# A change to a kernel

A Trainium2 kernel in raw Bass. Each change is traced through the code before it is run; then its result is given, and at the end why.

## The inputs

From the reference program:

~~~python
kernel_name = 'mk_decoder_postln_d2_seqx_r4_9b6bd0'
~~~

The reference program's inputs, by name, type and shape:

~~~text
x: float32 [16, 112, 1024]
ctx_1024: float32 [16, 375, 256]
mask_SxS2_ff0: float32 [112, 375]
L0_attn_mask: int32 [1024, 1024]
L0_attn_weight: float32 [1024, 1024]
L0_attn_bias: float32 [1024]
L0_ffn_Wq: float32 [64, 1024]
L0_ffn_Wr: float32 [48, 64]
L0_ffn_aux_keys: float32 [256, 64]
L0_ffn_aux_values: float32 [256, 1024]
L0_ffn_Wvd: float32 [64, 1024]
L0_ffn_Wvu: float32 [1024, 64]
L0_ffn_Wu1: float32 [256, 1024]
L0_ffn_bu1: float32 [256]
L0_ffn_Wu2: float32 [1, 256]
L0_ffn_bu2: float32 [1]
L0_ffn_gate_w1: float32 []
L0_ffn_gate_bias: float32 []
L0_ffn_log_rel: float32 [256]
L1_attn_weight_qkv: float32 [6144, 1024]
L1_attn_weight_proj: float32 [1024, 4096]
L1_ffn_A_w: float32 [512, 1024]
L1_ffn_B_w: float32 [1024, 512]
L1_ffn_Wq_w: float32 [16, 1024]
L1_ffn_keys: float32 [64, 16]
~~~

## The kernel

This version passes the check below. Parts that the changes do not touch are left out, as marked.

~~~python
from contextlib import ExitStack
import numpy as np
import concourse.bass as bass
from concourse import mybir
F32 = mybir.dt.float32
F32R = mybir.dt.float32r
I32 = mybir.dt.int32
ALU = mybir.AluOpType
ACT = mybir.ActivationFunctionType
AX = mybir.AxisListType
P = 128
B, S, D = 16, 112, 1024
T, C = 375, 256
KT = D // P
HD = 32
NG, NR = 8, 4
NH = NG * NR
TC, TJ = 125, 3
TP = T + 1
EPS = 1e-5
BOT, SLOTS, UH = 64, 256, 256
ROW = 1096
COL_Z, COL_LEARNED, COL_VAR = D, D + BOT, D + BOT + 1
NE, RANK = 64, 8
BN = NE * RANK
# ... lines 26 to 29 left out
    def next(self, sem, n=1):
        total = self.counts.get(sem.name, (sem, 0))[1] + n
        self.counts[sem.name] = (sem, total)
        return total
# ... lines 34 to 39 left out
def token_stage(nc, layer, io, sem):
    first = layer == 0
    with ExitStack() as ctx:
        def sb(name, shape, dt=F32):
            return ctx.enter_context(nc.sbuf_tensor(f"L{layer}_{name}", shape, dt))
        def s(name):
            return sem(f"L{layer}_{name}")
        wide = ctx.enter_context(nc.psum_tensor(f"L{layer}_wide", [P, 2, 512], F32))
        scores = ctx.enter_context(nc.psum_tensor(f"L{layer}_scores", [P, 3, 512], F32))
        turned = ctx.enter_context(nc.psum_tensor(f"L{layer}_turned", [P, 2, 512], F32))
        spare = ctx.enter_context(nc.psum_tensor(f"L{layer}_spare", [P, 512], F32))
        ident = sb("ident", [P, P])
        nmask = sb("nmask", [P, T])
        xcur = sb("xcur", [P, D])
        xnew = sb("xnew", [P, D])
        row = sb("row", [P, 1 if first else 2, D])
        attn = sb("attn", [P, D])
        tT_hi = sb("tT_hi", [P, KT, S], F32R)
        tT_lo = sb("tT_lo", [P, KT, S], F32R)
        qT_hi = sb("qT_hi", [P, KT, S], F32R)
        qT_lo = sb("qT_lo", [P, KT, S], F32R)
# ... lines 61 to 67 stand in the diff
        least = sb("least", [P, NH])
        rsum = sb("rsum", [P, NH])
        rinv = sb("rinv", [P, NH])
# ... lines 71 to 75 left out
        ld_x, ld_xt, ld_c, ld_xc, x_free, xt_free = s("ld_x"), s("ld_xt"), s("ld_c"), s("ld_xc"), s("x_free"), s("xt_free")
        ld_kq, ld_v, k_free, v_free = ([s(f"{n}{h}") for h in range(2)] for n in ("ld_kq", "ld_v", "k_free", "v_free"))
        q_stored, qT_free = s("q_stored"), s("qT_free")
        x_hi_ok, split_x, xb_ok, lin_ok, lin_read = s("x_hi_ok"), s("split_x"), s("xb_ok"), s("lin_ok"), s("lin_read")
        c_hi_ok, c_lo_ok, c_stored, x_ok = s("c_hi_ok"), s("c_lo_ok"), s("c_stored"), s("x_ok")
        turn_ok, q_hi_ok, q_lo_ok, q_read = s("turn"), s("q_hi"), s("q_lo"), s("q_read")
        turn2_ok, hi2_ok, lo2_ok = s("turn2"), s("hi2"), s("lo2")
        score_ok, least_ok, prob_ok = s("score"), s("least"), s("prob")
# ... lines 84 to 88 left out
        if first:
            gate_h_ok, gate_h_read, gelu_arg_ok, least_pen_ok = s("gate_h_ok"), s("gate_h_read"), s("gelu_arg_ok"), s("least_pen_ok")
            qaug_ok = s("qaug_ok")
# ... lines 92 to 98 stand in the diff
            w0_hi, w0_lo = sb("w0_hi", [P, KT, D], F32R), sb("w0_lo", [P, KT, D], F32R)
            xt = sb("xt", [P, KT, S])
            x_hi, x_lo = sb("x_hi", [P, KT, S], F32R), sb("x_lo", [P, KT, S], F32R)
            xb = sb("xb", [P, D])
            bias = sb("bias", [P, D])
            wu_hi, wu_lo = sb("wu_hi", [P, KT, UH], F32R), sb("wu_lo", [P, KT, UH], F32R)
            wq_hi, wq_lo = sb("wq_hi", [P, KT, BOT], F32R), sb("wq_lo", [P, KT, BOT], F32R)
            route = sb("route", [BOT + 1, 2 * SLOTS])
            u_val = sb("u_val", [P, 2, BOT])
            bu1, wu2, bu2 = sb("bu1", [P, UH]), sb("wu2", [P, UH]), sb("bu2", [P, 1])
            qaug = sb("qaug", [BOT + 1, S])
# ... lines 110 to 116 left out
            ua, ub, uc = sb("ua", [P, UH]), sb("ub", [P, UH]), sb("uc", [P, UH])
        else:
            bottleneck_ok, egate_ok, gatedT_ok, gated_ok, out_ok = (s("bottleneck_ok"), s("egate_ok"), s("gatedT_ok"), s("gated_ok"), s("out_ok"))
            out_read, sc_read = s("out_read"), s("sc_read")
            res_ok, rscore_ok, top_ok, z_hi_ok, z_lo_ok = (s("res_ok"), s("rscore_ok"), s("top_ok"), s("z_hi_ok"), s("z_lo_ok"))
            a_hi, a_lo = sb("a_hi", [P, KT, BN], F32R), sb("a_lo", [P, KT, BN], F32R)
            r_hi, r_lo = sb("r_hi", [P, KT, NE], F32R), sb("r_lo", [P, KT, NE], F32R)
            b_hi, b_lo = sb("b_hi", [P, 4, D], F32R), sb("b_lo", [P, 4, D], F32R)
            sc = sb("sc", [P, NE])
            sc1, sc2 = sb("sc1", [P, NE]), sb("sc2", [P, NE])
            top8, top16 = sb("top8", [P, 8]), sb("top16", [P, 8])
            egate = sb("egate", [P, NE])
            sel = sb("sel", [P, NE])
            sm = sb("sm", [P, 4])
            zg = sb("zg", [P, BN])
            z_hi, z_lo = sb("z_hi", [P, 4, S], F32R), sb("z_lo", [P, 4, S], F32R)
            res = sb("res", [P, D])
        once = ExitStack()
        def tmp(name, shape, dt=F32):
            return once.enter_context(nc.sbuf_tensor(f"L{layer}_once_{name}", shape, dt))
# ... lines 137 to 197 left out
        def _(pe):
            pe.wait_ge(small_in, 16 * len(small))
            if first:
# ... lines 201 to 209 left out
                pe.matmul(scores[0:BOT, 2, 0:SLOTS], wr[:], rkT[:], start=True, stop=True).then_inc(prep_pe, 1)
# ... lines 211 to 216 left out
        def _(dve):
# ... lines 218 to 222 left out
            def constants():
                dve.wait_ge(small_in, 16 * len(small))
                v.tensor_scalar(nmask[0:S, :], nmask[0:S, :], -1.0, None, ALU.mult)
                if first:
                    v.memset(qaug[BOT:BOT + 1, :], 1.0)
                    v.tensor_scalar(route[0:BOT, SLOTS:2 * SLOTS], keysT[:], BOT ** -0.5, None, ALU.mult)
                    dve.wait_ge(prep_pe, 1)
                    v.tensor_copy(rkT[:], wide[0:48, 1, 0:SLOTS]).then_inc(prep_dve, 1)
                    v.tensor_scalar(bm[:], wide[:, 0, 0:KT * 32].rearrange("p (k n) -> p k n", k=KT), 0.0, None, ALU.is_gt)
                    for j in range(2):
                        v.tensor_copy(u_val[:, j, :], scores[:, j, 0:BOT])
                    dve.wait_ge(prep_pe, 2)
                    v.tensor_scalar(route[0:BOT, 0:SLOTS], scores[0:BOT, 2, 0:SLOTS], 48 ** -0.5, None, ALU.mult)
                else:
                    dve.wait_ge(prep_pe, 1)
                    psum = wide[:, 0, :].rearrange("p (k e) -> p k e", k=KT)
                    v.tensor_copy(r_hi[:], psum)
                    dve.drain()
                    v.tensor_tensor(r_lo[:], psum, r_hi[:].bitcast(F32), ALU.subtract)
                dve.drain()
            split = 0
            for i in range(len(part_of) + 1):
# ... lines 245 to 249 left out
                if what == "sum":
                    v.tensor_reduce(part_of[i][3], chunk(i).rearrange("p (n j) -> p n j", j=32), AX.X, ALU.add).then_inc(chunk_done, 1)
# ... lines 252 to 254 left out
                if i >= 1 and part_of[i - 1][2] != "sum":
                    split += 1
                    dve.wait_ge(chunk_hi, split)
                    v.tensor_tensor(part_of[i - 1][4], chunk(i - 1), part_of[i - 1][3].bitcast(F32), ALU.subtract).then_inc(chunk_done, 1)
        once.close()
        def live(t):
# ... lines 261 to 273 stand in the diff
            ks, qs = io["ks"], io["qs"]
            def load_keys(nb, h):
                for copy in range(2):
                    for part in range(2):
                        rows = slice(2 * HD * copy + HD * part, 2 * HD * copy + HD * part + HD)
                        sp.dma_start(krep[rows, 4 * h:4 * h + 4, :].bitcast(F32),
# ... lines 280 to 283 left out
            def store_queries(w, nb, h):
                sp.wait_ge(q_lo_ok, w.next(q_lo_ok))
                for part, src in ((0, qT_hi), (1, qT_lo)):
                    sp.dma_start(qs[nb, part, h],
                                 src[:, 4 * h:4 * h + 4, :].rearrange("p g s -> p (g s)").bitcast(F32)).then_inc(q_stored, 16)
            def load_queries(nb, h):
                for part in range(2):
                    for copy in range(2):
                        rows = slice(2 * HD * part + HD * copy, 2 * HD * part + HD * copy + HD)
                        sp.dma_start(qrep[rows, h].rearrange("p r g s -> p r (g s)").bitcast(F32),
# ... lines 294 to 308 stand in the diff
                    sp.wait_ge(c_lo_ok, w.next(c_lo_ok))
                    for part, src in ((0, c_hi), (1, c_lo)):
                        for h in range(2):
# ... lines 312 to 314 left out
                if not first and on(2):
                    if on(1):
                        sp.wait_ge(x_free, w.next(x_free))
                    sp.dma_start(xnew[0:S, :], io["x4"][t + 2]).then_inc(ld_x, 16)
# ... lines 319 to 322 left out
                if first and on(-2):
                    sp.wait_ge(z_row_ok, w.next(z_row_ok))
                    sp.dma_start(io["rows"][t - 2][:, D:D + BOT + 2], z_row[0:S, :]).then_inc(z_stored, 16)
# ... lines 326 to 344 left out
                if first and on(2):
                    sp.wait_ge(x_free, w.next(x_free))
                    sp.dma_start(io["x1"][t + 2], xnew[0:S, :]).then_inc(x1_stored, 16)
                if on(1):
# ... lines 349 to 356 stand in the diff
            p = nc.gpsimd
            def root(w, i):
                pool.wait_ge(var_ok[i], w.next(var_ok[i]))
                p.tensor_scalar(veps[0:S, i:i + 1], mv[0:S, 2 * i + 1:2 * i + 2], EPS, None, ALU.add)
                pool.drain()
                p.tensor_tensor(rstd[0:S, i:i + 1], veps[0:S, i:i + 1], half[0:S], ALU.pow).then_inc(rstd_ok[i], 1)
            def residual(w, gq):
                cols = slice(512 * gq, 512 * gq + 512)
                pool.wait_ge(attn_out, w.next(attn_out))
                p.tensor_tensor(attn[0:S, cols], attn[0:S, cols], xcur[0:S, cols], ALU.add).then_inc(sum_ok, 1)
                if gq == 1:
                    pool.drain().then_inc(sum_done, 1)
            def add_bias(h):
                cols = slice(512 * h, 512 * h + 512)
                p.tensor_tensor(xb[0:S, cols], xb[0:S, cols], bias[0:S, cols], ALU.add).then_inc(xb_ok, 1)
            def body(t, w, on):
                if first and on(-2):
# ... lines 374 to 376 left out
                    p.tensor_scalar(ub[0:S, :], ub[0:S, :], 0.044715, 1.0, ALU.mult, ALU.add)
                    pool.drain()
                    p.tensor_tensor(ub[0:S, :], ub[0:S, :], ua[0:S, :], ALU.mult).then_inc(gelu_arg_ok, 1)
# ... lines 380 to 388 stand in the diff
                    pool.drain()
                    p.tensor_tensor(uc[0:S, :], uc[0:S, :], ua[0:S, :], ALU.mult).then_inc(gelu_ok, 1)
                if on(-1):
# ... lines 392 to 403 stand in the diff
        def moments(i):
            nc.vector.drain()
            nc.vector.bn_aggr(mv[0:S, 2 * i:2 * i + 2], st[0:S, 12 * i:12 * i + 12]).then_inc(var_ok[i], 1)
        def normed(dst, src, i, signal):
            nc.vector.tensor_scalar(dst[0:S, 0:D], src[0:S, 0:D], mv[0:S, 2 * i:2 * i + 1], rstd[0:S, i:i + 1],
                                    ALU.subtract, ALU.mult).then_inc(signal, 1)
        @block.tensor
        def _(pe):
            def turn_half(bank, src, h):
                for j in range(4):
                    k = 4 * h + j
                    mm = pe.transpose(bank[:, S * j:S * j + S], src[0:S, P * k:P * k + P], ident[0:S, 0:S])
                return mm
            def products(out, left, right, cols, kt, start, stop):
                n = 0
                for k in range(kt):
                    for a, c in split_passes(left[0], left[1], right[0], right[1]):
                        if start <= n < stop:
                            mm = pe.matmul(out, a[:, k, :], c[:, k, cols], start=(n == 0), stop=(n == 3 * kt - 1))
                        n += 1
                return mm
            def score(w, n):
                u, gi = divmod(n, 4)
                gq, r = divmod(u, NR)
                if n % 16 == 0:
                    pe.wait_ge(ld_kq[gq], w.next(ld_kq[gq], 16 * 8))
                pe.matmul(scores[0:S, n % 3, 0:TP], qrep[:, gq, r, gi, :], krep[:, 4 * gq + gi, :],
                          start=True, stop=True).then_inc(score_ok, 1)
            def turn(m):
                for j in range(TJ):
                    mm = pe.transpose(turned[0:TC, m % 2, S * j:S * j + S],
                                      probs[0:S, m % 4, TC * j:TC * j + TC], ident[0:S, 0:S])
# ... lines 436 to 438 left out
            def pv(w, u):
                gq, r = divmod(u, NR)
                if r == 0:
                    pe.wait_ge(ld_v[gq], w.next(ld_v[gq], 16))
                for j in range(TJ):
                    for gi in range(4):
                        g = 4 * gq + gi
                        mm = pe.matmul(wide[HD * gi:HD * gi + HD, gq, S * r:S * r + S],
                                       val[:, j, HD * g:HD * g + HD], probsT[:, (4 * u + gi) % 8, j, :],
                                       start=(j == 0), stop=(j == TJ - 1))
                if r == NR - 1:
                    mm.then_inc((pv_s, pv_v)[gq], 1)
            def heads_turned(w, n, on):
                this, last = on(0), on(-1)
# ... lines 453 to 468 stand in the diff
                pe.wait_ge(oT_done, w.next(oT_done))
                for j in range(4):
                    mm = pe.transpose(wide[0:S, gq, P * j:P * j + P], oT[:, 4 * gq + j, :], ident[:, :])
                    if j == 0:
                        mm.then_inc(v_free[gq], 1)
                mm.then_inc(attn_ok, 1)
            def banks(w, n, on):
# ... lines 476 to 478 left out
                    pe.wait_ge(attn_read, w.next(attn_read))
                if n == 24 and on(0):
# ... lines 481 to 496 stand in the diff
                    if n == step and on(lag):
                        if h == 1:
                            pe.wait_ge(q_read, w.next(q_read))
                        elif first:
                            pe.wait_ge(x_ok, w.next(x_ok))
                        else:
                            pe.wait_ge(ld_x, w.next(ld_x, 16))
                        turn_half(wide[:, 0, :], xnew, h).then_inc(turn_ok, 1)
            def tokens_turned(t, half, bank):
                turn_half(bank, row[:, (t - 1) % ROWS, :], half).then_inc(turn2_ok, 1)
# ... lines 507 to 515 stand in the diff
                        mm.then_inc(slotT_ok, 1)
                if on(-1):
                    if n == 16:
                        pe.wait_ge(x2_ok, w.next(x2_ok))
                        tokens_turned(t, 0, spare)
# ... lines 521 to 533 stand in the diff
                for j in range(2):
                    mm = pe.matmul(turned[0:S, Z_HEAD % 2, TJ * S:TJ * S + BOT], wT[:, j, :], u_val[:, j, :],
# ... lines 536 to 576 stand in the diff
            def body(t, w, on):
                for n in range(NH):
# ... lines 579 to 590 stand in the diff
                    queries(w, n, on)
                    weighted(w, n, on)
            turns(pe, body)
        @block.scalar
        def _(act):
            def heads(w, n, on):
                m = (n - 4) % NH
                if (on(0) if n >= 4 else on(-1)) and m % 3:
                    act.wait_ge(turned_s, w.next(turned_s))
                    nc.scalar.copy(probsT[:, m % 8, :, :],
                                   turned[0:TC, m % 2, 0:TJ * S].rearrange("p (j s) -> p j s", s=S)).then_inc(copied_s, 1)
# ... lines 602 to 614 stand in the diff
                        if h == 0 and on(lag - 1):
                            act.wait_ge(qT_free, w.next(qT_free))
                        nc.scalar.copy(qT_hi[:, 4 * h:4 * h + 4, :],
                                       wide[:, 0, 0:4 * S].rearrange("p (k s) -> p k s", s=S)).then_inc(q_hi_ok, 1)
# ... lines 619 to 631 stand in the diff
            def slot_ffn(w, n, on):
                if on(-2) and n == 7:
                    act.wait_ge(least_pen_ok, w.next(least_pen_ok))
                    nc.scalar.activation(slot_w[0:S, :], pen[0:S, :], ACT.Exp, bias=sm[0:S, 1:2], scale=1.0,
                                         accum_out=sm[0:S, 2:3]).then_inc(slot_exp_ok, 1)
# ... lines 637 to 663 stand in the diff
                        routed_ffn(w, n, on)
            turns(act, body)
# ... lines 666 to 672 stand in the diff
                    dve.wait_ge(z_stored, w.next(z_stored, 16))
                    v.tensor_copy(z_row[0:S, 0:BOT], turned[0:S, m % 2, TJ * S:TJ * S + BOT])
                if (on(0) if n >= 4 else on(-1)) and m % 3 == 0:
                    dve.wait_ge(turned_v, w.next(turned_v))
# ... lines 677 to 685 stand in the diff
                dve.wait_ge(attn_ok, w.next(attn_ok))
                v.tensor_tensor(
                    attn[0:S, 512 * gq:512 * gq + 512].rearrange("p (gi r d) -> p r gi d", gi=4, r=NR),
                    wide[0:S, gq, :].rearrange("p (r gi d) -> p r gi d", r=NR, gi=4),
                    rinv[0:S, 16 * gq:16 * gq + 16].rearrange("p (r gi) -> p r gi", r=NR)
                    .unsqueeze(3).broadcast_to([S, NR, 4, HD]), ALU.mult).then_inc(attn_read, 1)
                dve.drain().then_inc(attn_out, 1)
            def tokens(t, w, n, on):
                if on(-1) and n == 6:
                    dve.wait_ge(pv_v, w.next(pv_v))
                    v.tensor_copy(oT[:, 4:8, :], wide[:, 1, 0:4 * S].rearrange("p (u s) -> p u s", s=S)).then_inc(oT_v, 1)
# ... lines 697 to 701 left out
                if on(-1) and n == 12:
                    dve.wait_ge(sum_ok, w.next(sum_ok))
                    stats(attn, 1, 1)
                    moments(1)
                if on(-1) and n == 14:
# ... lines 707 to 709 left out
                    normed(row[:, (t - 1) % ROWS, :], attn, 1, x2_ok)
                    if first:
# ... lines 712 to 718 stand in the diff
                if on(0) and n == 19:
                    dve.wait_ge(ld_xc, w.next(ld_xc, 16))
# ... lines 721 to 724 left out
                    weigh(w, 0)
                if on(0) and n == 28:
# ... lines 727 to 733 stand in the diff
                if on(-2) and n == 4:
                    dve.wait_ge(ra_ok, w.next(ra_ok))
# ... lines 736 to 738 left out
                if on(-2) and n == 5:
# ... lines 740 to 742 left out
                    v.tensor_scalar(left[0:S, :], left[0:S, :], HUGE, -HUGE, ALU.mult, ALU.add)
                if on(-2) and n == 6:
                    dve.drain()
                    v.tensor_tensor_reduce(out=pen[0:S, :], in0=ra[0:S, SLOTS:2 * SLOTS], in1=left[0:S, :], scale=1.0,
                                           scalar=-HUGE, op0=ALU.add, op1=ALU.max, accum_out=sm[0:S, 0:1])
# ... lines 748 to 754 left out
                if on(-2) and n == 10:
# ... lines 756 to 758 left out
                    v.tensor_reduce(sm[0:S, 3:4], uc[0:S, :], AX.X, ALU.add)
                    v.tensor_scalar(sm[0:S, 2:3], mv[0:S, 3:4], rstd[0:S, 1:2], rstd[0:S, 1:2], ALU.mult, ALU.mult)
                if on(-2) and n == Z_HEAD + 4:
                    dve.drain()
                    v.tensor_tensor(z_row[0:S, BOT:BOT + 1], sm[0:S, 3:4], bu2[0:S, :], ALU.add)
                    v.tensor_copy(z_row[0:S, BOT + 1:BOT + 2], sm[0:S, 2:3])
                    dve.drain().then_inc(z_row_ok, 1)
            def routed_ffn(t, w, n, on):
                if on(-1) and n == 23:
                    dve.wait_ge(rscore_ok, w.next(rscore_ok))
                    v.tensor_copy(sc[0:S, :], wide[0:S, 1, 0:NE]).then_inc(sc_read, 1)
# ... lines 770 to 785 left out
                if on(-1) and n == 27:
                    dve.drain()
                    v.tensor_reduce(sm[0:S, 2:3], sel[0:S, :], AX.X, ALU.add)
                    dve.drain()
                    v.reciprocal(sm[0:S, 2:3], sm[0:S, 2:3])
# ... lines 791 to 814 stand in the diff
                        moments(2)
                if on(-2) and n == 20:
# ... lines 817 to 834 stand in the diff
                    normed(xnew, xb, 0, x_ok)
                    dve.drain().then_inc(x_free, 1)
            def queries(w, n, on):
                for h, (step, lag) in enumerate(Q_LO):
                    if n == step and on(lag):
                        dve.wait_ge(q_hi_ok, w.next(q_hi_ok))
                        v.tensor_tensor(qT_lo[:, 4 * h:4 * h + 4, :], wide[:, 0, 0:4 * S].rearrange("p (k s) -> p k s", s=S),
                                        qT_hi[:, 4 * h:4 * h + 4, :].bitcast(F32), ALU.subtract).then_inc(q_read, 1)
                        dve.drain().then_inc(q_lo_ok, 1)
                        if h == 1 and not first:
                            dve.sem_inc(x_free, 1)
                if first and on(1) and n == 7:
                    dve.wait_ge(c_hi_ok, w.next(c_hi_ok))
                    v.scalar_tensor_tensor(out=c_lo[:, :, 0:T], in0=craw[:], scalar=-float(HD) ** -0.5,
# ... lines 849 to 855 stand in the diff
                        if on(2):
                            linear(w, n, on)
# ... lines 858 to 867 left out
def self_attention(nc, io, sem):
    NBLK = S // 8
    NC = NBLK // 2
    TH = NC * P
# ... lines 872 to 875 left out
    CHUNKS = (slice(0, 512), slice(512, TH))
# ... lines 877 to 912 left out
    with ExitStack() as ctx:
        def sb(name, shape, dt=F32):
            return ctx.enter_context(nc.sbuf_tensor(f"sa_{name}", shape, dt))
        def s(name):
            return sem(f"sa_{name}")
        feat = ctx.enter_context(nc.psum_tensor("sa_feat", [P, 2, 2, 512], F32))
        score = ctx.enter_context(nc.psum_tensor("sa_score", [P, 512], F32))
# ... lines 920 to 928 left out
        x_hi, x_lo = sb("x_hi", [P, KT, TH], F32R), sb("x_lo", [P, KT, TH], F32R)
# ... lines 930 to 948 left out
        ld_x = [s(f"ld_x{j}") for j in range(4)]
# ... lines 950 to 962 left out
        def _(sp):
# ... lines 964 to 985 left out
            def reload_tokens():
                sp.wait_ge(part_stored, 32 * NC)
                for i, t in enumerate(CHUNKS):
                    sp.wait_ge(feat_ok, feat_count(NKV - 1, UNITS - 1, i))
                    for j in range(2):
                        k = slice(4 * j, 4 * j + 4)
                        for dst, src in ((x_hi, io["xt_hi"]), (x_lo, io["xt_lo"])):
                            sp.dma_start(dst[:, k, t].bitcast(F32), src[:, k, t]).then_inc(ld_x[2 * i + j], 16)
# ... lines 994 to 1000 left out
            sp.dma_start(z[:], blocks[:, :, D:D + BOT]).then_inc(ld_z, 16)
            for h in range(2):
                sp.dma_start(wvu[BOT * h:BOT * h + BOT, :], io["wvuT"]).then_inc(ld_wvu, 16)
# ... lines 1004 to 1030 left out
        def _(pool):
# ... lines 1032 to 1040 left out
            for i, (G, u, j) in enumerate(splits):
# ... lines 1042 to 1062 left out
                nc.gpsimd.tensor_tensor(lo, src, hi.bitcast(F32), ALU.subtract).then_inc(p_ok if u is None else unit_ok, 1)
# ... lines 1064 to 1067 left out
        def _(pe):
            def bank(*key):
# ... lines 1070 to 1101 left out
            def product(G, u, i, between={}):
                t = CHUNKS[i]
                n = 0
                for k in range(KT):
                    if k % 4 == 0 and u == K_UNIT and G == NKV:
                        pe.wait_ge(ld_x[2 * i + k // 4], 32)
# ... lines 1108 to 1121 left out
            def scores(G, j):
# ... lines 1123 to 1136 left out
            def weigh(G, c):
# ... lines 1138 to 1140 left out
                pe.matmul(bank("pv", G, c), val[:, c, :], probsT[:, :, c, :], start=True, stop=True).then_inc(pv_ok, 1)
# ... lines 1142 to 1207 left out
        def _(act):
# ... lines 1209 to 1233 left out
            def take_exp(G, j):
                act.wait_ge(arg_ok, QPG * G + j + 1)
                nc.scalar.activation(ex[:], sm[:], ACT.Exp).then_inc(exp_ok, 1)
# ... lines 1237 to 1303 left out
        def _(dve):
            v = nc.vector
            def gated_sum(half, c, row):
                for h in range(2):
                    cols = slice(512 * h, 512 * h + 512)
# ... lines 1309 to 1317 left out
                    v.scalar_tensor_tensor(out=row[:, cols], in0=ring[:, b, :], scalar=gate[:, NC * half + c:NC * half + c + 1],
                                           in1=row[:, cols], op0=ALU.mult, op1=ALU.add).then_inc(ring_free[b], 1)
# ... lines 1320 to 1325 left out
            def low_part(half, c):
                for h in range(2):
# ... lines 1328 to 1334 left out
                    v.tensor_tensor(dst, src, hi.bitcast(F32), ALU.subtract).then_inc(lo_ok, 1)
                    if half or c >= FIRST:
                        dve.drain().then_inc(ring_free[slot["turn", half, c, h][0]], 1)
            def softmax(G, j):
# ... lines 1339 to 1346 left out
                v.tensor_tensor(sm[:], sm[:], most[:].unsqueeze(2).broadcast_to([P, NC, 32]),
                                ALU.subtract).then_inc(arg_ok, 1)
# ... lines 1349 to 1359 left out
            def low_weighted(G, c):
                b = slot["pv", G, c][0]
                dve.wait_ge(o_hi_ok, NC * G + c + 1)
                v.tensor_tensor(o_lo[:, :, c % 3, :], ring[:, b, :].rearrange("p (j t) -> p j t", j=QPG),
                                o_hi[:, :, c % 3, :].bitcast(F32), ALU.subtract).then_inc(o_lo_ok, 1)
                dve.drain().then_inc(ring_free[b], 1)
            def accumulate(G):
                low_weighted(G, 0)
                low_weighted(G, 1)
                for c in range(NC):
                    for h in range(2):
                        cols = slice(512 * h, 512 * h + 512)
                        b = slot["proj", G, c, h][0]
                        dve.wait_ge(proj_ok, 2 * NC * G + 2 * c + h + 1)
                        v.tensor_tensor(acc[:, c, cols], acc[:, c, cols], ring[:, b, :], ALU.add).then_inc(ring_free[b], 1)
# ... lines 1375 to 1398 left out
            v.tensor_scalar(u_g[:], u_g[:], w1[:, 0:1], gb[:, 0:1], ALU.mult, ALU.add).then_inc(arg_gate, 1)
# ... lines 1400 to 1439 left out
    io = dict(io, ks=ks, qs=qs, x1=x1, out=out, rows_t=rows_t, x4_t=x4_t, x3=x3, xt_hi=xt_hi, xt_lo=xt_lo,
              rows=rows_t.rearrange("s b n -> b s n"), x4=x4_t.rearrange("s b n -> b s n"))
# ... lines 1442 to 1498 left out
~~~

## The check

Each version is built for the chip and then run in the instruction-level simulator with its race detector on. The run must end, and the outputs must be finite and agree with the reference within bounds. A version can fail by a data race, a semaphore race, a deadlock, NaN or inf, wrong values, a read of memory that it has not written, or a refusal by the build. The simulator fills memory that was never written with NaN and refuses most reads of bytes that still belong to an earlier tile.

## Change 1, to the kernel above

~~~diff
--- before.py
+++ after.py
@@ -61,7 +61,7 @@
         qrep = sb("qrep", [P, 2, NR, 4, S], F32R)
         krep = sb("krep", [P, NG, TP], F32R)
         val = sb("val", [TC, TJ, C])
-        masked = sb("masked", [P, 3, T])
+        masked = sb("masked", [P, 4, T])
         probs = sb("probs", [P, 4, T])
         probsT = sb("probsT", [TC, 8, TJ, S])
         oT = sb("oT", [P, 8, S])
@@ -92,7 +92,7 @@
             ra_ok, route_ok, row_ok, slotT_ok, slot_exp_ok = (s("ra_ok"), s("route_ok"), s("row_ok"), s("slotT_ok"), s("slot_exp_ok"))
             slot_w_ok, tanh_ok, wT_ok, z_ok = (s("slot_w_ok"), s("tanh_ok"), s("wT_ok"), s("z_ok"))
             ua_ok, gelu_ok, z_row_ok, z_stored = s("ua_ok"), s("gelu_ok"), s("z_row_ok"), s("z_stored")
-            x1_stored = s("x1_stored")
+            x1_stored, query_ok = s("x1_stored"), s("query_ok")
             z_row = sb("z_row", [P, BOT + 2])
             craw = sb("craw", [P, 2, T])
             c_hi, c_lo = sb("c_hi", [P, 2, TP], F32R), sb("c_lo", [P, 2, TP], F32R)
@@ -261,13 +261,25 @@
             return lambda lag: 0 <= t + lag < B
         def turns(eng, body):
             w = Counts(eng)
-            for t in range(-2, B + 2):
+            for t in range(-3 if first else -2, B + 2):
                 body(t, w, live(t))
             return w
         Z_HEAD, ROWS = 12, 1 if first else 2
         def copied(m):
             return copied_v if m % 3 == 0 else copied_s
-        Q_TURN, Q_HI, Q_LO, Q_DONE = ((28, 2), (1, 1)), ((29, 2), (2, 1)), ((30, 2), (3, 1)), (9, 1)
+        Q_TURN, Q_HI, Q_LO, Q_DONE = ((30, 2), (2, 1)), ((31, 2), (3, 1)), ((0, 1), (4, 1)), (9, 1)
+        def dealt(steps, n):
+            done = 0
+            for step, count in steps:
+                if step == n:
+                    return done, done + count
+                done += count
+            return 0, 0
+        LIN = (((3, 3), (4, 4), (6, 4), (7, 4), (8, 3), (10, 4), (11, 2)),
+               ((12, 2), (14, 3), (15, 3), (16, 1), (18, 4), (19, 4), (20, 2), (22, 5)))
+        QUERY, UPDATE = ((23, 12), (24, 12)), ((26, 8), (27, 8), (28, 8))
+        OUT = (((3, 2), (4, 2), (6, 3), (7, 3), (10, 2)), ((11, 4), (12, 4), (14, 4)))
+        ROUTER, NARROW = ((19, 8), (20, 8), (22, 8)), ((20, 1), (22, 2), (23, 5), (24, 3), (26, 5), (27, 4), (28, 4))
         block = ctx.enter_context(nc.Block())
         @block.sync
         def _(sp):
@@ -294,15 +306,18 @@
                                      qs[nb, part, h].rearrange("(r d) x -> d r x", r=NR)).then_inc(ld_kq[h], 16)
             def body(t, w, on):
                 if first and on(2):
-                    if on(1):
+                    sp.dma_start(xb[0:S, :], io["x"][t + 2]).then_inc(ld_x, 16)
+                if first and on(3):
+                    if on(2):
                         sp.wait_ge(xt_free, w.next(xt_free))
-                    sp.dma_start(xt[:], io["xT"][t + 2]).then_inc(ld_xt, 16)
-                    sp.dma_start(xb[0:S, :], io["x"][t + 2]).then_inc(ld_x, 16)
+                    sp.dma_start(xt[:], io["xT"][t + 3]).then_inc(ld_xt, 16)
                 if on(0):
                     if on(-1):
                         sp.wait_ge(k_free[1], w.next(k_free[1]))
                     load_keys(t, 1)
                     load_queries(t, 1)
+                if on(1):
+                    store_queries(w, t + 1, 0)
                 if on(1):
                     store_queries(w, t + 1, 1)
                 if first and on(1):
@@ -349,8 +364,6 @@
                     if on(0):
                         sp.wait_ge(v_free[0], w.next(v_free[0]))
                     load_values(t + 1, 0)
-                if on(2):
-                    store_queries(w, t + 2, 0)
             turns(sp, body)
         @block.gpsimd
         def _(pool):
@@ -380,9 +393,7 @@
                 if first and on(2):
                     pool.wait_ge(ld_x, w.next(ld_x, 16))
                     add_bias(0)
-                    pool.wait_ge(x_hi_ok, w.next(x_hi_ok))
-                    p.tensor_tensor(x_lo[:], xt[:], x_hi[:].bitcast(F32), ALU.subtract).then_inc(split_x, 1)
-                    pool.drain().then_inc(xt_free, 1)
+                    add_bias(1)
                 if first and on(-2):
                     pool.wait_ge(tanh_ok, w.next(tanh_ok))
                     p.tensor_scalar(uc[0:S, :], uc[0:S, :], 1.0, 0.5, ALU.add, ALU.mult)
@@ -392,12 +403,15 @@
                     residual(w, 1)
                     root(w, 1)
                 if first and on(2):
-                    add_bias(1)
                     root(w, 0)
                 if not first and on(-2):
                     root(w, 2)
                 if on(0):
                     residual(w, 0)
+                if first and on(3):
+                    pool.wait_ge(x_hi_ok, w.next(x_hi_ok))
+                    p.tensor_tensor(x_lo[:], xt[:], x_hi[:].bitcast(F32), ALU.subtract).then_inc(split_x, 1)
+                    pool.drain().then_inc(xt_free, 1)
             turns(pool, body)
         def stats(src, i, h):
             nc.vector.bn_stats(st[0:S, 12 * i + 6 * h:12 * i + 6 * h + 6], src[0:S, 512 * h:512 * h + 512])
@@ -453,16 +467,15 @@
                 if this if n >= 6 else last:
                     pe.wait_ge(copied((n - 6) % NH), w.next(copied((n - 6) % NH)))
                 if this if n >= 4 else last:
+                    pe.wait_ge(prob_ok, w.next(prob_ok))
                     turn((n - 4) % NH)
             def weighted(w, n, on):
                 if n % 4 == 1 and on(0 if n >= 9 else -1):
                     pv(w, (n - 9) % NH // 4)
-            def head_scored(w, n, on):
-                if on(-1) and n < 2:
-                    pe.wait_ge(prob_ok, w.next(prob_ok, 2 - n))
+            def head_scored(t, w, n, on):
                 if on(0):
-                    if n >= 3:
-                        pe.wait_ge(prob_ok, w.next(prob_ok))
+                    if NH * t + n >= 3:
+                        pe.wait_ge(least_ok, NH * t + n - 2)
                     score(w, n)
             def turn_out(w, gq):
                 oT_done = (oT_s, oT_v)[gq]
@@ -481,16 +494,20 @@
                     turn_out(w, 0)
                 if n == 28 and on(0):
                     pe.wait_ge(attn_read, w.next(attn_read))
-            def linear(w, n, on):
-                if n in (17, 25) and on(2):
+            def linear(t, w, n, on):
+                if not on(2):
+                    return
+                if n in (14, 25):
                     pe.wait_ge(lin_read, w.next(lin_read))
-                if n == 11 and on(2):
+                if n == 3:
+                    if on(-2):
+                        pe.wait_ge(ra_ok, t - 1)
                     pe.wait_ge(split_x, w.next(split_x))
-                for h, n0 in ((0, 11), (1, 17)):
-                    if n0 <= n < n0 + 4 and on(2):
-                        i = 6 * (n - n0)
-                        mm = products(wide[0:S, 1, :], (x_hi, x_lo), (w0_hi, w0_lo), slice(512 * h, 512 * h + 512), KT, i, i + 6)
-                        if i == 18:
+                for h, bank in enumerate((spare, wide[:, 1, :])):
+                    i, j = dealt(LIN[h], n)
+                    if i < j:
+                        mm = products(bank[0:S, :], (x_hi, x_lo), (w0_hi, w0_lo), slice(512 * h, 512 * h + 512), KT, i, j)
+                        if j == 3 * KT:
                             mm.then_inc(lin_ok, 1)
             def queries(w, n, on):
                 for h, (step, lag) in enumerate(Q_TURN):
@@ -507,9 +524,9 @@
             def slot_ffn(t, w, n, on):
                 if on(-2):
                     if n == 0:
-                        pe.wait_ge(qaug_ok, w.next(qaug_ok))
+                        pe.wait_ge(gate_h_read, w.next(gate_h_read))
                         pe.matmul(spare[0:S, :], qaug[:, :], route[:, :], start=True, stop=True).then_inc(route_ok, 1)
-                    if n == 11:
+                    if n == 14:
                         pe.wait_ge(slot_w_ok, w.next(slot_w_ok))
                         for j in range(2):
                             mm = pe.transpose(spare[:, S * j:S * j + S], slot_w[0:S, P * j:P * j + P], ident[0:S, 0:S])
@@ -521,13 +538,19 @@
                     if n == 20:
                         pe.wait_ge(lo2_ok, w.next(lo2_ok))
                         tokens_turned(t, 1, spare)
-                    if n == 25:
+                    if n == 23:
                         pe.wait_ge(lo2_ok, w.next(lo2_ok))
-                        products(spare[0:BOT, UH:UH + S], (wq_hi, wq_lo), (tT_hi, tT_lo), slice(0, S), KT, 0, 3 * KT)
-                    if 26 <= n < 29:
-                        i = 8 * (n - 26)
-                        mm = products(spare[0:S, 0:UH], (tT_hi, tT_lo), (wu_hi, wu_lo), slice(0, UH), KT, i, i + 8)
-                        if n == 28:
+                    i, j = dealt(QUERY, n)
+                    if i < j:
+                        mm = products(spare[0:BOT, UH:UH + S], (wq_hi, wq_lo), (tT_hi, tT_lo), slice(0, S), KT, i, j)
+                        if j == 3 * KT:
+                            mm.then_inc(query_ok, 1)
+                    if n == 26:
+                        pe.wait_ge(qaug_ok, w.next(qaug_ok))
+                    i, j = dealt(UPDATE, n)
+                    if i < j:
+                        mm = products(spare[0:S, 0:UH], (tT_hi, tT_lo), (wu_hi, wu_lo), slice(0, UH), KT, i, j)
+                        if j == 3 * KT:
                             mm.then_inc(gate_h_ok, 1)
             def slot_values(w):
                 pe.wait_ge(wT_ok, w.next(wT_ok))
@@ -536,41 +559,39 @@
                                    start=(j == 0), stop=(j == 1))
                 mm.then_inc(z_ok, 1)
             def routed_ffn(t, w, n, on):
-                if on(-2):
-                    if n == 0:
+                if on(-1):
+                    if n == 31:
                         pe.wait_ge(gated_ok, w.next(gated_ok))
                         for j in range(4):
                             mm = pe.transpose(spare[:, S * j:S * j + S], zg[0:S, P * j:P * j + P], ident[0:S, 0:S])
                         mm.then_inc(gatedT_ok, 1)
-                    if n == 4:
+                if on(-2):
+                    if n == 3:
                         pe.wait_ge(z_lo_ok, w.next(z_lo_ok))
-                    if 4 <= n < 8:
-                        i = 3 * (n - 4)
-                        mm = products(spare[0:S, :], (z_hi, z_lo), (b_hi, b_lo), slice(0, 512), 4, i, i + 3)
-                    if 11 <= n < 14:
-                        i = 4 * (n - 11)
-                        mm = products(wide[0:S, 1, :], (z_hi, z_lo), (b_hi, b_lo), slice(512, 1024), 4, i, i + 4)
-                    if n in (7, 13):
-                        mm.then_inc(out_ok, 1)
-                    if n in (16, 17):
-                        pe.wait_ge(out_read, w.next(out_read))
+                    for h, bank in enumerate((spare, wide[:, 1, :])):
+                        i, j = dealt(OUT[h], n)
+                        if i < j:
+                            mm = products(bank[0:S, :], (z_hi, z_lo), (b_hi, b_lo), slice(512 * h, 512 * h + 512), 4, i, j)
+                            if j == 12:
+                                mm.then_inc(out_ok, 1)
+                    if n == 16:
+                        pe.wait_ge(out_read, w.next(out_read, 2))
                 if on(-1):
                     if n == 16:
                         pe.wait_ge(x2_ok, w.next(x2_ok))
-                        tokens_turned(t, 0, spare)
-                    if n == 17:
-                        tokens_turned(t, 1, wide[:, 1, :])
-                    if n == 21:
-                        pe.wait_ge(lo2_ok, w.next(lo2_ok, 2))
-                    if 21 <= n < 23:
-                        i = 12 * (n - 21)
-                        mm = products(wide[0:S, 1, 0:NE], (tT_hi, tT_lo), (r_hi, r_lo), slice(0, NE), KT, i, i + 12)
-                        if n == 22:
+                        tokens_turned(t, 0, wide[:, 1, :])
+                        tokens_turned(t, 1, spare)
+                    if n in (19, 20):
+                        pe.wait_ge(lo2_ok, w.next(lo2_ok))
+                    i, j = dealt(ROUTER, n)
+                    if i < j:
+                        mm = products(wide[0:S, 1, 0:NE], (tT_hi, tT_lo), (r_hi, r_lo), slice(0, NE), KT, i, j)
+                        if j == 3 * KT:
                             mm.then_inc(rscore_ok, 1)
-                    if 23 <= n < 29:
-                        i = 4 * (n - 23)
-                        mm = products(spare[0:S, :], (tT_hi, tT_lo), (a_hi, a_lo), slice(0, BN), KT, i, i + 4)
-                        if n == 28:
+                    i, j = dealt(NARROW, n)
+                    if i < j:
+                        mm = products(spare[0:S, :], (tT_hi, tT_lo), (a_hi, a_lo), slice(0, BN), KT, i, j)
+                        if j == 3 * KT:
                             mm.then_inc(bottleneck_ok, 1)
                     if n == 25:
                         pe.wait_ge(sc_read, w.next(sc_read))
@@ -579,12 +600,12 @@
                     heads_turned(w, n, on)
                     if first and n == Z_HEAD + 4 and on(-2):
                         slot_values(w)
-                    head_scored(w, n, on)
+                    head_scored(t, w, n, on)
                     if n == Q_DONE[0] and on(Q_DONE[1]):
                         pe.wait_ge(q_read, w.next(q_read))
                     banks(w, n, on)
                     if first:
-                        linear(w, n, on)
+                        linear(t, w, n, on)
                         slot_ffn(t, w, n, on)
                     else:
                         routed_ffn(t, w, n, on)
@@ -602,13 +623,13 @@
                 e = (n - 1) % NH
                 if on(0) if n >= 1 else on(-1):
                     act.wait_ge(least_ok, w.next(least_ok))
-                    nc.scalar.activation(probs[0:S, e % 4, :], masked[0:S, e % 3, :], ACT.Exp,
+                    nc.scalar.activation(probs[0:S, e % 4, :], masked[0:S, e % 4, :], ACT.Exp,
                                          bias=least[0:S, e:e + 1], scale=-1.0,
                                          accum_out=rsum[0:S, e:e + 1]).then_inc(prob_ok, 1)
                 if on(0) and n == 22:
                     act.wait_ge(pv_s, w.next(pv_s))
                     nc.scalar.copy(oT[:, 0:4, :], wide[:, 0, 0:4 * S].rearrange("p (u s) -> p u s", s=S)).then_inc(oT_s, 1)
-            def queries(w, n, on):
+            def queries(t, w, n, on):
                 for h, (step, lag) in enumerate(Q_HI):
                     if n == step and on(lag):
                         act.wait_ge(turn_ok, w.next(turn_ok))
@@ -619,13 +640,15 @@
                 if first and on(1) and n == 4:
                     act.wait_ge(ld_c, w.next(ld_c, 16))
                     nc.scalar.mul(c_hi[:, :, 0:T], craw[:], -float(HD) ** -0.5).then_inc(c_hi_ok, 1)
-                if first and on(2) and n == 5:
+                if first and on(3) and n == 25:
+                    if on(2):
+                        act.wait_ge(lin_ok, 2 * (t + 3))
                     act.wait_ge(ld_xt, w.next(ld_xt, 16))
                     nc.scalar.copy(x_hi[:], xt[:]).then_inc(x_hi_ok, 1)
             def tokens(w, n, on):
                 if on(-1) and n in ((17, 21) if first else (17, 18)):
                     h = int(n != 17)
-                    bank = spare if first or h == 0 else wide[:, 1, :]
+                    bank = spare if first or h == 1 else wide[:, 1, :]
                     act.wait_ge(turn2_ok, w.next(turn2_ok))
                     nc.scalar.copy(tT_hi[:, 4 * h:4 * h + 4, :],
                                    bank[:, 0:4 * S].rearrange("p (k s) -> p k s", s=S)).then_inc(hi2_ok, 1)
@@ -637,27 +660,27 @@
                 if on(-2) and n == 6:
                     act.wait_ge(gelu_arg_ok, w.next(gelu_arg_ok))
                     nc.scalar.activation(uc[0:S, :], ub[0:S, :], ACT.Tanh, scale=0.7978845608028654).then_inc(tanh_ok, 1)
-                if on(-2) and n == 12:
+                if on(-2) and n == 15:
                     act.wait_ge(slotT_ok, w.next(slotT_ok))
                     nc.scalar.copy(wT[:, :, :], spare[:, 0:2 * S].rearrange("p (j s) -> p j s", s=S)).then_inc(wT_ok, 1)
-                if on(-1) and n == 30:
-                    act.wait_ge(gate_h_read, w.next(gate_h_read))
+                if on(-1) and n == 25:
+                    act.wait_ge(query_ok, w.next(query_ok))
                     nc.scalar.copy(qaug[0:BOT, :], spare[0:BOT, UH:UH + S]).then_inc(qaug_ok, 1)
-                if on(-2) and n == 3:
+                if on(-2) and n == 2:
                     act.wait_ge(route_ok, w.next(route_ok))
                     nc.scalar.copy(ra[0:S, :], spare[0:S, :]).then_inc(ra_ok, 1)
             def routed_ffn(w, n, on):
                 if on(-1) and n == 24:
                     act.wait_ge(top_ok, w.next(top_ok))
                     nc.scalar.activation(egate[0:S, :], sc[0:S, :], ACT.Exp, bias=sm[0:S, 1:2], scale=1.0).then_inc(egate_ok, 1)
-                if on(-2) and n == 1:
+                if on(-2) and n == 0:
                     act.wait_ge(gatedT_ok, w.next(gatedT_ok))
                     nc.scalar.copy(z_hi[:, :, :], spare[:, 0:4 * S].rearrange("p (j s) -> p j s", s=S)).then_inc(z_hi_ok, 1)
             def body(t, w, on):
                 for n in range(NH):
                     heads(w, n, on)
                     tokens(w, n, on)
-                    queries(w, n, on)
+                    queries(t, w, n, on)
                     if first:
                         slot_ffn(w, n, on)
                     else:
@@ -666,7 +689,7 @@
         @block.vector
         def _(dve):
             v = nc.vector
-            def heads(w, n, on):
+            def heads(t, w, n, on):
                 m = (n - 4) % NH
                 if first and m == Z_HEAD and on(-2):
                     dve.wait_ge(z_ok, w.next(z_ok))
@@ -677,9 +700,11 @@
                     v.tensor_copy(probsT[:, m % 8, :, :],
                                   turned[0:TC, m % 2, 0:TJ * S].rearrange("p (j s) -> p j s", s=S)).then_inc(copied_v, 1)
                 if on(0):
+                    if NH * t + n >= 4:
+                        dve.wait_ge(prob_ok, NH * t + n - 3)
                     dve.wait_ge(score_ok, w.next(score_ok))
                     v.tensor_tensor_reduce(
-                        out=masked[0:S, n % 3, :], in0=scores[0:S, n % 3, 0:T], in1=nmask[0:S, :],
+                        out=masked[0:S, n % 4, :], in0=scores[0:S, n % 3, 0:T], in1=nmask[0:S, :],
                         scale=1.0, scalar=HUGE, op0=ALU.add, op1=ALU.min,
                         accum_out=least[0:S, n:n + 1]).then_inc(least_ok, 1)
             def weigh(w, gq):
@@ -712,7 +737,7 @@
                         dve.drain().then_inc(row_ok, 1)
                 if on(-1) and n in ((18, 22) if first else (18, 19)):
                     h = int(n != 18)
-                    bank = spare if first or h == 0 else wide[:, 1, :]
+                    bank = spare if first or h == 1 else wide[:, 1, :]
                     dve.wait_ge(hi2_ok, w.next(hi2_ok))
                     v.tensor_tensor(tT_lo[:, 4 * h:4 * h + 4, :], bank[:, 0:4 * S].rearrange("p (k s) -> p k s", s=S),
                                     tT_hi[:, 4 * h:4 * h + 4, :].bitcast(F32), ALU.subtract).then_inc(lo2_ok, 1)
@@ -727,7 +752,7 @@
                     dve.wait_ge(sum_ok, w.next(sum_ok))
                     stats(attn, 1, 0)
             def slot_ffn(w, n, on):
-                if on(-1) and n == 30:
+                if on(-1) and n == 29:
                     dve.wait_ge(gate_h_ok, w.next(gate_h_ok))
                     v.tensor_tensor(ua[0:S, :], spare[0:S, 0:UH], bu1[0:S, :], ALU.add).then_inc(gate_h_read, 1)
                     dve.drain().then_inc(ua_ok, 1)
@@ -791,24 +816,24 @@
                     dve.drain()
                     v.tensor_scalar(sel[0:S, :], sel[0:S, :], sm[0:S, 2:3], None, ALU.mult)
                     dve.drain()
-                if on(-1) and n == 30:
+                if on(-1) and n == 29:
                     dve.wait_ge(bottleneck_ok, w.next(bottleneck_ok))
                     v.tensor_tensor(zg[0:S, :].rearrange("p (e k) -> p e k", k=RANK),
                                     spare[0:S, :].rearrange("p (e k) -> p e k", k=RANK),
                                     sel[0:S, :].unsqueeze(2).broadcast_to([S, NE, RANK]), ALU.mult).then_inc(gated_ok, 1)
-                if on(-2) and n == 2:
+                if on(-2) and n == 1:
                     dve.wait_ge(z_hi_ok, w.next(z_hi_ok))
                     v.tensor_tensor(z_lo[:, :, :], spare[:, 0:4 * S].rearrange("p (j s) -> p j s", s=S),
                                     z_hi[:, :, :].bitcast(F32), ALU.subtract).then_inc(z_lo_ok, 1)
-                if on(-2) and n in (8, 14):
-                    h = n // 14
+                if on(-2) and n in (11, 15):
+                    h = n // 15
                     if h == 0:
                         dve.wait_ge(stored, w.next(stored, 16))
                     cols = slice(512 * h, 512 * h + 512)
                     dve.wait_ge(out_ok, w.next(out_ok))
                     v.scalar_tensor_tensor(out=res[0:S, cols], in0=(spare[0:S, :], wide[0:S, 1, :])[h], scalar=2.0,
                                            in1=row[0:S, (t - 2) % ROWS, cols], op0=ALU.mult, op1=ALU.add).then_inc(out_read, 1)
-                if on(-2) and n in (10, 16):
+                if on(-2) and n in (13, 16):
                     dve.drain()
                     stats(res, 2, n // 16)
                     if n == 16:
@@ -817,18 +842,18 @@
                     dve.wait_ge(rstd_ok[2], w.next(rstd_ok[2]))
                     normed(res, res, 2, res_ok)
             def linear(w, n, on):
-                if n in (16, 22):
-                    h = n // 22
+                if n in (12, 23):
+                    h = n // 23
                     cols = slice(512 * h, 512 * h + 512)
                     dve.wait_ge(xb_ok, w.next(xb_ok))
                     dve.wait_ge(lin_ok, w.next(lin_ok))
-                    v.tensor_tensor(xb[0:S, cols], wide[0:S, 1, :], xb[0:S, cols], ALU.add).then_inc(lin_read, 1)
-                if n in (17, 23):
-                    dve.drain()
-                    stats(xb, 0, n // 23)
-                if n == 23:
+                    v.tensor_tensor(xb[0:S, cols], (spare[0:S, :], wide[0:S, 1, :])[h], xb[0:S, cols], ALU.add).then_inc(lin_read, 1)
+                if n in (13, 24):
+                    dve.drain()
+                    stats(xb, 0, n // 24)
+                if n == 24:
                     moments(0)
-                if n == 26:
+                if n == 27:
                     dve.wait_ge(rstd_ok[0], w.next(rstd_ok[0]))
                     if on(1):
                         dve.wait_ge(x1_stored, w.next(x1_stored, 16))
@@ -849,7 +874,7 @@
                                            in1=c_hi[:, :, 0:T].bitcast(F32), op0=ALU.mult, op1=ALU.subtract).then_inc(c_lo_ok, 1)
             def body(t, w, on):
                 for n in range(NH):
-                    heads(w, n, on)
+                    heads(t, w, n, on)
                     tokens(t, w, n, on)
                     queries(w, n, on)
                     if first:
~~~

### Trace

1. Hunks in order.
- `masked` grows from 3 to 4 slots, 375 × 4 = 1500 bytes per partition.
- `query_ok` is a new semaphore for the first layer.
- `turns` starts at -3 when first; Q steps move; `dealt`, LIN, QUERY, UPDATE, OUT, ROUTER, NARROW are new.
- SP: `xt` loads three turns ahead; `store_queries(w, t + 1, 0)` moves from the end of the previous turn.
- Pool: both `add_bias` together; the `x_lo` split moves to the end of the body under on(3).
- PE: score waits on `least_ok`, turn on `prob_ok`; linear uses `spare` for half 0; slot_ffn and routed_ffn are re-dealt.
- ACT and DVE: matching steps, banks and waits.

2. Deal sums. LIN[0] = 3+4+4+4+3+4+2 = 24; LIN[1] = 2+3+3+1+4+4+2+5 = 24; QUERY 24; UPDATE 24; OUT[0] = 2+2+3+3+2 = 12; OUT[1] = 12; ROUTER 24; NARROW = 1+2+5+3+5+4+4 = 24. `j == 3 * KT` and `j == 12` are therefore reached, and start/stop flags fall on the first and last product.

3. Do two waiters share counts correctly on `prob_ok`? PE's `turn` takes next once per head. Head m turns at n=m+4, and ACT raises `prob_ok` for e at step e+1, so the count is exact. DVE uses absolute `NH * t + n - 3`: at global head g it waits for g-3 exps, that is head g-4 done. `masked` slot g%4 was read by exp g-4. Closed by `dve.wait_ge(prob_ok, NH * t + n - 3)`.

4. The score bank n%3 is indexed by n in a turn, with 32 % 3 = 2. At turn edge n=0 uses bank 0; earlier 30→0, 31→1. Score g waits `least_ok >= g-2`, hence heads up to g-3 read. Head n=0 of the next turn (g=32) waits for head 29, but bank 0 was last written by n=30, g=30. The wait of 30 covers heads 0..29 only. So does anything order DVE's reduction of head 30 before PE's score into bank 0 at g=32?

5. The old code had, at n<2 on(-1), `prob_ok` waits of 2-n counts, n=0 waiting two and so reaching head 30. The new absolute wait is one short at the edge: score 32 waits `least_ok >= 30`, while head 30's reduction gives count 31. n=1 (bank 1, last used by 31, count 32) waits 31. n=2 (bank 2, last used by 29) waits 32, which is fine. Which other wait can give the order? PE at t, n=0 runs `heads_turned` first: `this` for n>=4 else `last`, so n=0 waits `prob_ok` and turns head 28. `copied((0 - 6) % 32)` is head 26's copy.

6. PE order before score (t,0): `prob_ok` for head 28 (count 29 in the turn). ACT's exp 28 says nothing of DVE's head 30. `copied(26)`: 26%3=2, by ACT. Does a DVE event after head 30's reduction reach PE earlier? DVE runs step n: heads (copy m=n-4, then reduction n), tokens, queries, then the stage work. Reduction 30 is at DVE step 30. PE in step 31 or step 0 before the score would need to wait, directly or through another engine, on a DVE signal from step 30 after the reduction, or later.

7. PE waits in step 31, first layer: copied(25), 25%3=1, ACT; `prob_ok` 27; score 31 waits `least_ok >= 29` in its turn; `Q_TURN[0]` at (30, 2) waits `x_ok`, raised by DVE after step 27. Q_TURN[1] at (31,2) waits `q_read`, but what raises that? DVE `q_read` comes from Q_LO. Q_LO still reads as before in unseen lines or the changed tuple: `Q_TURN, Q_HI, Q_LO, Q_DONE = ((30, 2), (2, 1)), ((31, 2), (3, 1)), ((0, 1), (4, 1)), (9, 1)` unpacks as Q_TURN=((30,2),(2,1)), Q_HI=((31,2),(3,1)), Q_LO=((0,1),(4,1)). So the h=1 turn is at n=2 and lies after score 0. `banks` for first-layer step 31 shows no wait in the printed lines.

8. Second layer, step 31: `pe.wait_ge(gated_ok, ...)`, raised by DVE at step 29 after bottleneck. It comes after reduction 29 in DVE order, before reduction 30, so head 30 is uncovered. In the first layer step 31 has no slot_ffn work; QUERY and UPDATE end at 28. `weighted` at n%4==1 waits `ld_v` only, at step 29 or 1; `n=1` runs after score 1.

9. Could the chain through ACT reach it? PE's score 32 needs ACT exp 28 and copy 26. ACT copies m at step n=m+4: copy 26 is at ACT step 30 and exp e=29 follows it there, so copy 26 depends on exp 28 (step 29). Exp 28 needs `least_ok` 29. Nothing reaches head 30. The DVE wait for reduction 30 needs `score_ok` 31 and `prob_ok` 27 only, a lower bound of progress and not an order.

10. Is the access real, then? Score 32 writes `scores[0:S, 0, 0:TP]` with n % 3 = 0; DVE's reduction at n=30 reads `scores[0:S, 0, 0:T]`. Same bank, same quadrants. The Trainium skill's PSUM page says a TensorE write beside a VectorE read of one bank × quadrant raises a collision, so an ordering wait is required. The `ld_kq[0]` wait at n%16==0 for turn t+1 comes before score 0: `pe.wait_ge(ld_kq[gq], ...)`. Those SP loads follow `store_queries`, whose `q_lo_ok` wait is a DVE signal. Does that carry the order?

11. `load_keys(t+1, 0)` and its queries are in SP's body t at lines left out. `store_queries(w, t + 1, 0)` is now in SP body t under on(1), and waits the h=0 `q_lo_ok` from DVE at (0, 1), that is step 0 of turn t. The load of block t+1 half 0 therefore depends only on DVE step 0 of turn t, plus `k_free[0]`, freed by scores of half 0 (around step 15) or similar. Neither comes after DVE step 30 of turn t. The unseen lines might hold a later wait, but heads 16 to 31 use `krep` half 1, so half 0 need not wait for it.

12. For t=0 the formula is clean: n>=3 waits n-2. At t=1, n=0: 32 >= 3, wait 30. The edge miss is real for every turn from 1, in both layers. It shows as a race if the detector compares happens-before.

13. Other places. `probs` e%4: exp g overwrites slot of g-4 and needs `turn` g-4 done; ACT at step n waits turned_s or PE progress as before; `least_ok` g follows score g, which on PE follows turn g-4 issued at the same step in `heads_turned`. ACT's exp of g runs after score g, which completes after the turn since matmuls complete in order.

14. First-layer `spare`: LIN[0] starts at n=3 after `ra_ok >= t - 1`. The `ra` copy at slot turn t is the (t-1)th (t=2 gives 1), so it fits. `lin_read` at n=14 precedes the slot transposes on `spare`. `spare` at n=0 waits `gate_h_read`, raised at DVE step 29. On the tail turns with on(-2) but not on(2), `ra` is read at ACT step 2 and `slot_w_ok` orders n=14. `x_hi` is rewritten after `lin_ok >= 2 * (t + 3)`, both halves of blocks up to t+2. `x_lo` on Pool follows `x_hi_ok`, hence after those products.

15. Second-layer `spare`: z transposes at 31 after `gated_ok`; OUT[0] at 3 after `z_lo_ok`; tokens at 16 after two `out_read`. NARROW at n=20 starts on `spare` after `lo2_ok` of both halves (19 and 20). ROUTER at 19 writes `wide` bank 1 after the first `lo2_ok`, yet 8 products i=0..7 cover k=0..2 only, inside half 0; `bank = spare if first or h == 1` puts half 0 on `wide`. Consistent. The `wide` bank 1 handover to pv at 25 holds through `sc_read`.

16. Weighing: the score-bank edge has no ordering wait in the printed lines, because bank n % 3 restarts every 32 heads while `least_ok` counts as if it ran on. It is certain in the dependency graph from turn 1 of the first layer. No earlier deadlock was found. The forecast is a data race between PE's score at n=0 or n=1 and DVE's reduction of head 30 or 31; the remaining doubt is an omitted wait that restores the order.

Verdict before the run: it fails with a data race (chance of passing: 20 in 100).

### Result

The version failed with a data race.

~~~text
PsumBankConflict: PSUM bank conflict (core 0): PE WRITE(L0_scores) and the earlier DVE READ(L0_scores) both use PSUM bank 2, partitions 0-31, and nothing orders them: the earlier instruction is DVE instruction #148 and engine PE is only synchronized with DVE instructions through #147.
Prior Instruction I-11307 : DVE TENSOR_TENSOR_REDUCE_ADD_MIN wait:S[L0_score]>=31 out=[dt.float32@L0_masked_set+750:[[1500, 112], [1, 375]], dt.float32@L0_least_set+30:[[32, 112], [1, 1]]] in=[dt.float32@L0_scores_set:[[1536, 112], [1, 375]], dt.float32@L0_nmask_set:[[375, 112], [1, 375]], 300000000000000000000000000000000000000, 1] isa_opcode=174 verify=True op_name=TENSOR_TENSOR_REDUCE_ADD_MIN rd1_en=True subdim=0 shape=CustomDveShape.TTSS imm2=0.0 row=1 perf_max=0 stateful=False 
Current Instruction I-2018 :  PE Matmult wait:S[L0_ld_kq0]>=256 out=[dt.float32@L0_scores_set:[[1536, 112], [1, 376]]] in=[dt.float32r@L0_krep_set:[[3008, 128], [1, 376]], dt.float32r@L0_qrep_set:[[3584, 128], [1, 112]]] start_tensor_calc=True stop_tensor_calc=True tile_size=(128, 128) tile_position=(0, 0)  update:S[L0_score]++1
~~~

## Trying a fix

Step 5 found it: the prior instruction's `least` offset 30 is head 30, whose `L0_score` wait is 31, and PE's `ld_kq0` matmul is head 32 in bank 0. `least_ok` must reach 31 there and 32 at head 33. One wait line covers both layers and both banks.

~~~diff
--- before.py
+++ after.py
@@ -476,5 +476,5 @@
                 if on(0):
                     if NH * t + n >= 3:
-                        pe.wait_ge(least_ok, NH * t + n - 2)
+                        pe.wait_ge(least_ok, NH * t + n - 2 + int(n < 2))
                     score(w, n)
             def turn_out(w, gq):
~~~

The waits become 31 at head 32, then 32 for heads 33 and 34, so each rewritten score bank has been read. Reductions 30 and 31 need only scores and turns that PE issues before the waiting score, and exps 26 and 27, so no cycle appears. `masked` and `probs` use period 4, which divides 32. The main risk is another fault in the moved banks or stores, especially behind left-out lines, that the first failure hid. Chance of passing: 80 in 100.

The patched version passed the check.

The run confirms the patch, which was not run on a chip. It cures the fault: scores 32 and 33 now wait for reductions 30 and 31, the last reads of their banks. "need only scores and turns" is false: ahead of them in DVE's order stand waits for `rstd_ok[0]` (step 27) and `gate_h_ok` (step 29) in the first layer. No other printed place shows the slip.

## Why change 1 failed

A running count protects a slot only if the wait at each reuse reaches the slot's last read. The new wait covers reductions up to three heads back. Where `n % 3` restarts, the last use of banks 0 and 1 is only two heads back. Before the change, `w.next(prob_ok, 2 - n)` protected the edge: 29 counts in turn 0, then two, made 31 exps before n = 0, and exp 30 follows reduction 30.

The ordering rule comes from the Trainium skill on PSUM, which reports collision errors and wrong data when a TensorE write and a VectorE read of the same bank and 32-partition quadrant overlap in time. On a chip the scores could come out wrong; this was not run there.

The trace in hindsight. The forecast was right, and the cause is the one reported. Steps 4 and 5 decided it.

Step 7 is false in "Q_TURN[1] at (31,2) waits `q_read`": that pair is `Q_HI[0]`, and `Q_TURN[1]` is (2, 1), as the same step then reads. Its "Q_LO still reads as before in unseen lines" is also false: the printed tuple sets `Q_LO` to (0, 1), (4, 1).

Step 8 is false in "waits `ld_v` only, at step 29 or 1": `pv` waits for `ld_v` only when r is 0, which is n = 9 and n = 25, so at 29 and 1 it waits for nothing. Step 14's "`ra` is read at ACT step 2" is false as worded: that copy reads `spare` and writes `ra`.

Step 11 rested on left-out lines for the load's position and for `k_free[0]`. Its "depends only on DVE step 0 of turn t" is false: the waits for the h = 1 `q_lo_ok` (DVE step 4) and, in the first layer, `c_lo_ok` (DVE step 7) are printed ahead of every left-out line of SP's body. Both still come before DVE step 30, so the conclusion stands. The message settles that doubt, since PE had passed its wait on the key and query loads and still lacked the order. Step 12's "both layers" was not shown by a run for the second layer: the failing run stopped in the first, and the patched version changes the wait in both.

To carry over. When a change rewrites a wait as a formula on a running count, check at each reuse that the count reaches the slot's last read. Where the index restarts each turn and the number of slots does not divide the number of heads, check the turn edge separately. The index may keep restarting if the wait allows for it, as the patch does: with 32 heads and 3 slots it adds the one count that was missing at n = 0 and n = 1.
